# A change to a kernel

A Trainium2 kernel in Tile. Each change is traced through the code before it is run; then its result is given, and at the end why.

## The inputs

From the reference program:

~~~python
kernel_name = 'mk_macaron_d1_jaxref_r8_473f1d'
~~~

The reference program's inputs, by name, type and shape:

~~~text
L0_attn_x: float32 [8, 512, 128]
L0_attn_Wq: float32 [128, 1024]
L0_attn_Wk: float32 [128, 1024]
L0_attn_Wv: float32 [128, 1024]
L0_attn_Wb: float32 [128, 8]
L0_attn_Wa: float32 [128, 8]
L0_attn_Wo: float32 [1024, 128]
L0_attn_ln1_w: float32 [128]
L0_attn_ln1_b: float32 [128]
L0_attn_ln2_w: float32 [128]
L0_attn_ln2_b: float32 [128]
L0_attn_W1: float32 [128, 512]
L0_attn_b1: float32 [512]
L0_attn_W2: float32 [512, 128]
L0_attn_b2: float32 [128]
L0_ffn_w1_w: float32 [512, 128]
L0_ffn_w1_s: float32 [512]
L0_ffn_w2_w: float32 [512, 128]
L0_ffn_w2_s: float32 [512]
L0_ffn_h1_w: float32 [512, 512]
L0_ffn_h1_s: float32 [512]
L0_ffn_h2_w: float32 [512, 512]
L0_ffn_h2_s: float32 [512]
L0_ffn_w3_w: float32 [128, 512]
L0_ffn_w3_s: float32 [128]
~~~

## The kernel

This version passes the check below. Parts that the changes do not touch are left out, as marked.

~~~python
from contextlib import ExitStack
import concourse.bass as bass
import concourse.tile as tile
from concourse import mybir
from concourse.masks import make_identity
from concourse._compat import with_exitstack
F32 = mybir.dt.float32
F16 = mybir.dt.float16
I32 = mybir.dt.int32
AF = mybir.ActivationFunctionType
ALU = mybir.AluOpType
PSUM = bass.MemoryType.PSUM
DRAM = bass.MemoryType.DRAM
P = 128
NB, T, D = 8, 512, 128
V_S1, V_S2, V_H1, V_H2, V_L1W, V_L1B, V_L2W, V_L2B, V_B1 = 0, 4, 8, 12, 16, 17, 18, 19, 20
NVEC = 24
# ... lines 18 to 27 stand in the diff
class Ctx:
    pass
def bc4(ap):
    return ap.unsqueeze(2).to_broadcast([P, 4, P])
def flat(t):
    return t.rearrange("p a b -> p (a b)")
class Kern:
    def __init__(self, nc, tc, ctx, A, C, fast):
        self.nc, self.tc, self.A, self.C, self.fast = nc, tc, A, C, fast
        self.BF = BF_FAST if fast else BF_GEN
        ent = ctx.enter_context
        sfx = "f" if fast else "g"
        self.wp = wp = ent(tc.tile_pool(name="wp" + sfx, bufs=1))
        self.small = ent(tc.tile_pool(name="sm" + sfx, bufs=self.BF["small"]))
        self.pp = ent(tc.tile_pool(name="pp" + sfx, bufs=1, space=PSUM))
        self.dp = ent(tc.tile_pool(name="dp" + sfx, bufs=1, space=DRAM))
        self.x1d = [self.dp.tile([T, D], F32, tag=f"x1d{b}", name=f"x1d{b}") for b in range(NB)]
        self.zd = [self.dp.tile([T, D], F32, tag=f"zd{b}", name=f"zd{b}") for b in range(NB)]
        self.z2d = [self.dp.tile([T, D], F32, tag=f"z2d{b}", name=f"z2d{b}") for b in range(NB)]
        with tc.tile_pool(name="st" + sfx, bufs=2) as stage:
            self.load_weights(wp, stage)
        self.pk = ent(tc.tile_pool(name="pk" + sfx, bufs=1))
        dball = wp.tile([P, 2 * NDB, 4, P], F16, tag="dball", name="dball")
# ... lines 51 to 56 stand in the diff
        return self.pk.tile(shape or [P, 4, P], F16, tag=tag, name=name or tag, bufs=self.BF[tag])
    def ps(self, kind, name, shape=None):
        return self.pp.tile(shape or [P, 4, P], F32, tag="p" + kind, name=name, bufs=PSB[kind])
    def split16(self, src, hi, lo, scale, ehi, elo):
        nc = self.nc
        if ehi is nc.scalar:
            nc.scalar.activation(hi, src, AF.Copy, scale=scale)
        else:
            ehi.tensor_scalar(hi, src, scale, 0.0, ALU.mult, ALU.add)
        if scale == 1.0:
            elo.tensor_tensor(lo, src, hi, ALU.subtract)
        else:
            nc.vector.scalar_tensor_tensor(lo, src, scale, hi, ALU.mult, ALU.subtract)
    def load_weights(self, wp, stage):
        nc, A, C = self.nc, self.A, self.C
        def stg(ap, n):
            st = stage.tile([P, 2048], F32, tag="stage", name="stage")
# ... lines 74 to 78 left out
        self.F = {}
        for i, (n, ap, w) in enumerate((("w1", A["w1"], 512), ("w2", A["w2"], 512), ("h1", kpo("h1"), 2048),
                                        ("h2", kpo("h2"), 2048), ("w3", kpo("w3"), 512))):
            t = wp.tile([P, w], dt, tag="F" + n, name="F" + n)
# ... lines 83 to 91 left out
        def pair(n, ap, w):
            hi = wp.tile([P, w], F16, tag=n + "h", name=n + "h")
# ... lines 94 to 96 left out
        self.Wk = pair("Wk", A["Wk"], 1024)
        self.Wq = pair("Wq", A["Wq"], 1024)
        self.Wv = pair("Wv", A["Wv"], 1024)
        self.A1 = pair("W1", A["W1"], 512)
        self.A2 = tuple(t.rearrange("p (k o) -> p k o", k=4) for t in pair("W2", kpo("W2"), 512))
# ... lines 102 to 111 left out
        hs = HS if self.fast else 1.0
        self.sc = wp.tile([P, 12], F32, tag="sc", name="sc")
        vec = C.vec
        nc.vector.tensor_scalar(self.sc[:, 0:4], vec[:, V_S2 : V_S2 + 4], hs, None, ALU.mult)
        nc.vector.tensor_scalar(self.sc[:, 4:12], vec[:, V_H1 : V_H1 + 8], 1.0 / hs, None, ALU.mult)
        self.w3b = wp.tile([P, P], F32, tag="w3b", name="w3b")
# ... lines 118 to 121 left out
    def mm(self, ps, terms):
        seq = []
        for (wh, wl), (xh, xl) in terms:
            seq.append((wh, xh))
            if xl is not None:
                seq.append((wh, xl))
            if wl is not None:
                seq.append((wl, xh))
        for i, (w, x) in enumerate(seq):
            self.nc.tensor.matmul(ps, w, x, start=(i == 0), stop=(i == len(seq) - 1))
    def rsqrt(self, out, var, n, eps, tag, pool_eng):
        nc, small = self.nc, self.small
        h = small.tile([P, n], F32, tag=tag + "h", name="rs_h")
# ... lines 135 to 142 stand in the diff
                nc.gpsimd.tensor_tensor(u, y, y, ALU.mult)
                nc.gpsimd.tensor_tensor(u, u, h, ALU.mult)
                nc.gpsimd.tensor_scalar(u, u, -1.0, 1.5, ALU.mult, ALU.add)
# ... lines 146 to 244 stand in the diff
        yield
    def f_ln(self, f):
        f.z = self.t32("a", "fz")
        yield from self.layernorm(f.x, f.z)
    def f1_ln(self, f):
        f.x = self.t32("fx", "x")
        f.dst = self.x1d[f.b]
        self.nc.sync.dma_start(f.x, self.tok(self.A["x"][f.b]))
        yield
        yield from self.f_ln(f)
    def f2_ln(self, f):
        nc, b = self.nc, f.b
        f.dst = self.A["out"][b]
        z2 = self.t32("a", "z2f")
        nc.sync.dma_start(z2, self.tok(self.z2d[b]))
        x1 = f.x = self.t32("fx", "x1f")
        nc.sync.dma_start(x1, self.tok(self.x1d[b]))
        yield
        f.n = self.t32("a", "n2")
        yield from self.layernorm(z2, f.n)
        nc.gpsimd.tensor_tensor(x1, x1, z2, ALU.add)
# ... lines 266 to 308 stand in the diff
        nc, C, vec = self.nc, self.C, self.C.vec
        p = self.to_T(S.n32, "B")
        yield
        nT = self.t32("a", "nT", [P, 512])
# ... lines 313 to 342 stand in the diff
        yield
        S.bp = self.t32("bp", shape=[P, 4, 8])
        nc.vector.tensor_copy(S.bp, pbt)
# ... lines 346 to 356 stand in the diff
        for i, (n, w) in enumerate(seq):
# ... lines 358 to 407 stand in the diff
            if h % 2 == 1:
# ... lines 409 to 419 stand in the diff
        )
# ... lines 421 to 432 stand in the diff
        nc.vector.tensor_tensor_scan(flat(gam), flat(azB), flat(gam), 0.0, ALU.mult, ALU.add)
        yield
        pG = self.ps(kind, "pG")
        yield from self.prod_T(pG, G.kT, G.kT)
        G.L = L = self.t32("L")
        nc.vector.tensor_tensor(L, pG, gam, ALU.mult)
        yield
        for i in range(4):
            bs = slice(32 * i, 32 * i + 32)
# ... lines 442 to 463 stand in the diff
                    yield
                nc.gpsimd.tensor_tensor(G.qg, t32, G.gB, ALU.mult)
            else:
# ... lines 467 to 518 stand in the diff
        g0 = c * 8 + hg * 4
        for i in range(4):
            bs = slice(32 * i, 32 * i + 32)
            nc.sync.dma_start(Db[bs, :, bs], S.dd[g0 : g0 + 4, i, :, :].rearrange("h s t -> s h t"))
            nc.sync.dma_start(Dt[bs, :, bs], S.ddt[g0 : g0 + 4, i, :, :].rearrange("h s t -> s h t"))
# ... lines 524 to 533 stand in the diff
            pz = self.ps("T", "pz")
# ... lines 535 to 547 stand in the diff
            yield
    def stage_V(self, S, c):
        nc = self.nc
        for hg in range(2):
            ps = self.proj(S, c, hg, self.Wv)
# ... lines 553 to 571 stand in the diff
        nc.scalar.copy(R16, v)
        yield
        py = self.ps(f"L{hg}", "py")
        for h in range(4):
            nc.tensor.matmul(py[:, h, :], G.Z[:, h, :], R16[:, h, :], start=True, stop=True)
        yield
        Y0 = self.t16("Y0")
        nc.scalar.copy(Y0, py)
        yield
        pe = self.ps(f"L{hg}", "pe")
        for h in range(4):
            nc.tensor.matmul(pe[:, h, :], G.Lh[:, h, :], Y0[:, h, :], start=True, stop=False)
            nc.tensor.matmul(pe[:, h, :], G.Ll[:, h, :], Y0[:, h, :], start=False, stop=True)
        yield
        r16 = self.t16("r16")
        nc.vector.tensor_tensor(r16, v, pe, ALU.subtract)
# ... lines 588 to 633 stand in the diff
def run_all(*gens):
# ... lines 635 to 759 stand in the diff
    C = Ctx()
# ... lines 761 to 766 stand in the diff
        program(Kern(nc, tc, c2, A, C, True))
def layout(inp):
    import numpy as np
    g = lambda n: np.asarray(inp["L0_attn_" + n])
    f = lambda n: np.asarray(inp["L0_ffn_" + n])
    cols = lambda a: a.reshape(-1, P).T
    vec = np.concatenate(
        [cols(f("w1_s")), cols(f("w2_s")), cols(f("h1_s")), cols(f("h2_s")),
         cols(g("ln1_w")), cols(g("ln1_b")), cols(g("ln2_w")), cols(g("ln2_b")), cols(g("b1"))], axis=1)
    rows = np.stack([f("w3_s"), g("b2")])
    a = {"x": g("x"), "Wq": g("Wq"), "Wk": g("Wk"), "Wv": g("Wv"), "Wb": g("Wb"), "Wa": g("Wa"), "Wo": g("Wo"),
# ... lines 778 to 780 left out
def kernel(**inputs):
# ... lines 782 to 785 left out
    arrays, A = {}, {}
    for k, v in layout(inputs).items():
        arrays["in_" + k] = v
        A[k] = nc.dram_tensor("in_" + k, v.shape, mybir.dt.from_np(v.dtype), kind="ExternalInput").ap()
    A["out"] = nc.dram_tensor("out_0", (NB, T, D), F32, kind="ExternalOutput").ap()
# ... lines 791 to 794 left out
~~~

## The check

Each version is built for the chip and then run in the instruction-level simulator with its race detector on. The run must end, and the outputs must be finite and agree with the reference within bounds. A version can fail by a data race, a semaphore race, a deadlock, NaN or inf, wrong values, a read of memory that it has not written, or a refusal by the build. The simulator fills memory that was never written with NaN and refuses most reads of bytes that still belong to an earlier tile. Tile gives a tile its slot at its first write; tiles of one tag take their slots in the order in which the code first writes them, while other ready work may be reordered; a deadlock over slots is found when the kernel is built. The race detector takes semaphore waits and drains, with what follows from them, as order. Queue order serves between TensorE's matmuls and transposes, except in the row-tile case below; on another engine it does not order a compute instruction's write after an earlier compute instruction's read, whatever the distance. It also counts as data races, when nothing orders them, two engines on one PSUM bank and 32-partition quadrant, reads included; two matmuls from different row tiles of one tiling mode into one bank and quadrant; and two Pool instructions in which different Q7 cores both read or both write the same 16 partitions, the cores being counted from each operand's start partition. A wait on an engine's compute instruction covers its earlier compute instructions. Most reads of SBUF or PSUM bytes last written under another tensor's name are refused, padding included.

## Change 1, to the kernel above

~~~diff
--- before.py
+++ after.py
@@ -18,10 +18,10 @@
 WS = 256.0
 HS = 16.0
 NDB = 2
-KN = dict(qsq="act", ksq="act", rs="dve", qg="pool", gp="fp16", fhi="pool")
+KN = dict(qsq="act", ksq="act", rs="dve", qg="pool", gp="fp16", fhi="pool", flo="dve", npe=False, ype=False)
 BF_FAST = dict(n=2, bp=2, qk=6, a=3, bcB=2, gam=2, kT=1, L=2, kTh=3, kTl=3, v=2, N=1, Zt=2, Za=2, R16=2, Y0=2, r16=1,
-               YI=2, S=3, zs=1, PT=8, Lh=8, Ll=8, Kt=6, kg=6, qg=6, gc=6, Z=4,
-               fx=2, ft=3, fh=8, fl=8, small=2, dr=3)
+               LT=1, Dm=1, Dtmp=1, Y=2, S=3, zs=1, PT=8, Lh=8, Ll=8, Kt=6, kg=6, qg=6, gc=6, Z=4,
+               fx=2, ft=2, fh=8, fl=8, small=2, dr=3)
 BF_GEN = dict(BF_FAST)
 PSB = dict(F=3, L0=1, L1=1, B=2, T=1)
 TCARGS = {"schedule_with_timeline_sim": True}
@@ -51,6 +51,15 @@
         nc.gpsimd.memset(dball, 0.0)
         self.dbs = [(dball[:, 2 * i], dball[:, 2 * i + 1]) for i in range(NDB)]
         self.cnt = 0
+        self.group, self.before = None, []
+    def act(self, out, src, func, **kw):
+        ins = self.nc.scalar.activation(out, src, func, **kw).ins
+        if func != self.group:
+            self.group, self.before, self.now = func, getattr(self, "now", []), []
+        self.now.append(ins)
+        for i in self.before:
+            self.tc.add_manual_dep(ins, i.name, mybir.DependencyInfo(mybir.DependencyClass.NoSync, mybir.DependencyReason.DATA),
+                                   reason="one table at a time")
     def t32(self, tag, name=None, shape=None):
         return self.pk.tile(shape or [P, 4, P], F32, tag=tag, name=name or tag, bufs=self.BF[tag])
     def t16(self, tag, name=None, shape=None):
@@ -135,8 +144,10 @@
         u = small.tile([P, n], F32, tag=tag + "u", name="rs_u")
         y = small.tile([P, n], F32, tag=tag + "y", name="rs_y")
         nc.vector.tensor_scalar(h, var, 0.5, 0.5 * eps, ALU.mult, ALU.add)
+        yield
         magic = float(0x5F3759DF - (1 << 22))
         nc.vector.tensor_scalar(y.bitcast(I32), h.bitcast(I32), -0.5, magic, ALU.mult, ALU.add)
+        yield
         for it in range(3):
             o = out if it == 2 else y
             if pool_eng:
@@ -146,99 +157,124 @@
                 nc.gpsimd.tensor_tensor(o, u, y, ALU.mult)
             else:
                 nc.vector.tensor_tensor(u, y, y, ALU.mult)
+                yield
                 nc.vector.scalar_tensor_tensor(u, u, -1.0, h, ALU.mult, ALU.mult)
+                yield
                 nc.vector.scalar_tensor_tensor(o, u, 1.5, y, ALU.add, ALU.mult)
+            yield
     def layernorm(self, src, dst):
         nc, small = self.nc, self.small
         st = small.tile([P, 4, 6], F32, tag="ln_st", name="ln_st")
         mv = small.tile([P, 4, 2], F32, tag="ln_mv", name="ln_mv")
         for c in range(4):
             nc.vector.bn_stats(st[:, c, :], src[:, c, :])
+        yield
         for c in range(4):
             nc.vector.bn_aggr(mv[:, c, :], st[:, c, :])
+        yield
         rs = small.tile([P, 4], F32, tag="ln_rs", name="ln_rs")
-        self.rsqrt(rs, mv[:, :, 1], 4, 1e-5, "ln", False)
-        yield
+        yield from self.rsqrt(rs, mv[:, :, 1], 4, 1e-5, "ln", False)
         for c in range(4):
             nc.gpsimd.tensor_scalar(dst[:, c, :], src[:, c, :], mv[:, c, 0:1], rs[:, c : c + 1], ALU.subtract, ALU.mult)
         yield
     def tok(self, d):
         return d.rearrange("(c p) d -> p c d", p=P)
-    def hidden(self, src, scale):
-        nc = self.nc
-        if not self.fast:
-            return (src,)
-        hi = self.t16("fh", shape=[P, 512])
-        lo = self.t16("fl", shape=[P, 512])
-        e = {"pool": nc.gpsimd, "dve": nc.vector, "act": nc.scalar}[KN["fhi"]]
-        self.split16(src, hi, lo, scale, e, nc.vector)
-        return hi, lo
-    def hid32(self):
-        return self.t32("ft" if self.fast else "fh", "hf", [P, 512])
     def to_T(self, z, kind):
         p = self.ps(kind, "zT")
         for c in range(4):
             self.nc.tensor.transpose(p[:, c, :], z[:, c, :], self.C.ident)
         return flat(p)
+    def split(self, f, dst, n, scale):
+        nc = self.nc
+        for _ in range(n):
+            src = f.act.pop(0)
+            if not self.fast:
+                dst.append((src,))
+                yield
+                continue
+            hi, lo = self.t16("fh", shape=[P, 512]), self.t16("fl", shape=[P, 512])
+            if KN["fhi"] == "act":
+                nc.scalar.activation(hi, src, AF.Copy, scale=scale)
+            else:
+                nc.gpsimd.tensor_scalar(hi, src, scale, 0.0, ALU.mult, ALU.add)
+            dst.append((hi, lo))
+            yield
+            if KN["flo"] == "pool" and scale == 1.0:
+                nc.gpsimd.tensor_tensor(lo, src, hi, ALU.subtract)
+            elif scale == 1.0:
+                nc.vector.tensor_tensor(lo, src, hi, ALU.subtract)
+            else:
+                nc.vector.scalar_tensor_tensor(lo, src, scale, hi, ALU.mult, ALU.subtract)
+            yield
     def f_T(self, f):
-        nc = self.nc
-        p = self.to_T(f.z, "F")
-        yield
+        f.ps.append(self.to_T(f.z, "F"))
+        yield
+    def f_T_act(self, f):
+        p = f.ps.pop(0)
         if self.fast:
-            zh = self.t16("fh", "fzh", [P, 512])
-            zl = self.t16("fl", "fzl", [P, 512])
-            nc.scalar.copy(zh, p)
-            nc.vector.tensor_tensor(zl, p, zh, ALU.subtract)
+            zh, zl = self.t16("fh", "fzh", [P, 512]), self.t16("fl", "fzl", [P, 512])
             f.zT = (zh, zl)
+            self.nc.scalar.copy(zh, p)
+            yield
+            self.nc.vector.tensor_tensor(zl, p, zh, ALU.subtract)
         else:
             z32 = self.hid32()
-            nc.scalar.copy(z32, p)
             f.zT = (z32,)
-        yield
+            self.nc.scalar.copy(z32, p)
+        yield
+    def hid32(self):
+        return self.t32("ft" if self.fast else "fh", "hf", [P, 512])
     def f_gate(self, f):
-        nc, F, vec = self.nc, self.F, self.C.vec
-        f.hs = []
         for j in range(4):
             fs = slice(j * P, (j + 1) * P)
             pa, pb = flat(self.ps("F", "pa")), flat(self.ps("F", "pb"))
-            for w, pp in ((F["w1"], pa), (F["w2"], pb)):
+            f.ps.append((pa, pb))
+            for w, pp in ((self.F["w1"], pa), (self.F["w2"], pb)):
                 for i, x in enumerate(f.zT):
-                    nc.tensor.matmul(pp, w[:, fs], x, start=(i == 0), stop=(i == len(f.zT) - 1))
-            yield
+                    self.nc.tensor.matmul(pp, w[:, fs], x, start=(i == 0), stop=(i == len(f.zT) - 1))
+            yield
+    def f_gate_act(self, f):
+        nc = self.nc
+        for j in range(4):
+            pa, pb = f.ps.pop(0)
             si = self.t32("ft", "si", [P, 512])
-            nc.scalar.activation(si, pa, AF.Silu, scale=vec[:, V_S1 + j : V_S1 + j + 1])
+            self.act(si, pa, AF.Silu, scale=self.C.vec[:, V_S1 + j : V_S1 + j + 1])
+            yield
             hf = self.hid32()
+            f.act.append(hf)
             nc.vector.scalar_tensor_tensor(hf, pb, self.sc[:, j : j + 1], si, ALU.mult, ALU.mult)
             yield
-            f.hs.append(self.hidden(hf, 1.0))
-            yield
-    def f_h(self, f):
-        nc, F = self.nc, self.F
-        hs = f.hs
-        for w, o in ((F["h1"], 4), (F["h2"], 8)):
-            nh = []
-            for j in range(4):
-                pa = flat(self.ps("F", "pa"))
-                for k in range(4):
-                    for i, x in enumerate(hs[k]):
-                        nc.tensor.matmul(pa, w[:, k, j * P : (j + 1) * P], x, start=(k == 0 and i == 0),
-                                         stop=(k == 3 and i == len(hs[k]) - 1))
+    def f_h(self, f, l):
+        w, hs = self.F[("h1", "h2")[l]], f.lay[l]
+        for j in range(4):
+            pa = flat(self.ps("F", "pa"))
+            f.ps.append(pa)
+            for k in range(4):
+                for i, x in enumerate(hs[k]):
+                    self.nc.tensor.matmul(pa, w[:, k, j * P : (j + 1) * P], x, start=(k == 0 and i == 0),
+                                          stop=(k == 3 and i == len(hs[k]) - 1))
                 yield
-                hf = self.hid32()
-                nc.scalar.activation(hf, pa, AF.Gelu, scale=self.sc[:, o + j : o + j + 1])
-                yield
-                nh.append(self.hidden(hf, HS))
-                yield
-            hs = nh
+    def f_h_act(self, f, l):
+        for j in range(4):
+            hf = self.hid32()
+            f.act.append(hf)
+            o = 4 + 4 * l + j
+            self.act(hf, f.ps.pop(0), AF.Gelu, scale=self.sc[:, o : o + 1])
+            yield
+    def f_o(self, f):
+        hs = f.lay[2]
         po = self.ps("F", "po")
+        f.ps.append(po)
         for c in range(4):
             for k in range(4):
                 for i, x in enumerate(hs[k]):
-                    nc.tensor.matmul(po[:, c, :], x[:, c * P : (c + 1) * P], F["w3"][:, k, :], start=(k == 0 and i == 0),
-                                     stop=(k == 3 and i == len(hs[k]) - 1))
-            yield
+                    self.nc.tensor.matmul(po[:, c, :], x[:, c * P : (c + 1) * P], self.F["w3"][:, k, :],
+                                          start=(k == 0 and i == 0), stop=(k == 3 and i == len(hs[k]) - 1))
+            yield
+    def f_o_act(self, f):
+        nc = self.nc
         tmp = self.t32("ft", "fo")
-        nc.vector.tensor_tensor(tmp, po, self.w3b.unsqueeze(1).to_broadcast([P, 4, P]), ALU.mult)
+        nc.vector.tensor_tensor(tmp, f.ps.pop(0), self.w3b.unsqueeze(1).to_broadcast([P, 4, P]), ALU.mult)
         yield
         nc.gpsimd.tensor_tensor(f.x, f.x, tmp, ALU.add)
         nc.sync.dma_start(self.tok(f.dst), f.x)
@@ -266,43 +302,51 @@
         nc.gpsimd.tensor_tensor(x1, x1, self.b2b.unsqueeze(1).to_broadcast([P, 4, P]), ALU.add)
         yield
     def f2_w(self, f):
-        nc, vec = self.nc, self.C.vec
-        p = self.to_T(f.n, "F")
-        yield
-        nT = self.t32("ft", "nT", [P, 512])
-        nc.scalar.activation(nT, p, AF.Identity, bias=vec[:, V_L2B : V_L2B + 1], scale=vec[:, V_L2W : V_L2W + 1])
-        nh = self.t16("n16", "n2h", [P, 512]) if not self.fast else self.t16("fh", "n2h", [P, 512])
-        nl = self.t16("n16", "n2l", [P, 512]) if not self.fast else self.t16("fl", "n2l", [P, 512])
-        self.split16(nT, nh, nl, 1.0, nc.vector, nc.vector)
-        yield
-        hs = []
+        f.ps.append(self.to_T(f.n, "F"))
+        yield
         for j in range(4):
             pa = flat(self.ps("F", "pa"))
-            self.mm(pa, [(sl(self.A1, ALL, slice(j * P, (j + 1) * P)), (nh, nl))])
-            yield
+            f.ps.append(pa)
+            self.mm(pa, [(sl(self.A1, ALL, slice(j * P, (j + 1) * P)), f.n16)])
+            yield
+        po = self.ps("F", "po")
+        f.ps.append(po)
+        for c in range(4):
+            self.mm(po[:, c, :], [(sl(f.w[k], ALL, slice(c * P, (c + 1) * P)), sl(self.A2, ALL, k, ALL)) for k in range(4)])
+            yield
+    def f2_w_act(self, f):
+        nc, vec = self.nc, self.C.vec
+        nT = self.t32("ft", "nT", [P, 512])
+        nc.scalar.activation(nT, f.ps.pop(0), AF.Identity, bias=vec[:, V_L2B : V_L2B + 1], scale=vec[:, V_L2W : V_L2W + 1])
+        f.act.append(nT)
+        yield
+        for j in range(4):
             hf = self.t32("ft", "hf", [P, 512])
-            nc.scalar.activation(hf, pa, AF.Gelu, bias=vec[:, V_B1 + j : V_B1 + j + 1], scale=1.0 / WS)
-            yield
-            hi = self.t16("n16" if not self.fast else "fh", "a1h", [P, 512])
-            lo = self.t16("n16" if not self.fast else "fl", "a1l", [P, 512])
-            e = {"pool": nc.gpsimd, "dve": nc.vector, "act": nc.scalar}[KN["fhi"]]
-            self.split16(hf, hi, lo, HS, e, nc.vector)
-            hs.append((hi, lo))
-            yield
-        po = self.ps("F", "po")
-        for c in range(4):
-            self.mm(po[:, c, :], [(sl(hs[k], ALL, slice(c * P, (c + 1) * P)), sl(self.A2, ALL, k, ALL)) for k in range(4)])
-            yield
-        nc.vector.scalar_tensor_tensor(f.x, po, 1.0 / (WS * HS), f.x, ALU.mult, ALU.add)
-        yield
+            f.act.append(hf)
+            self.act(hf, f.ps.pop(0), AF.Gelu, bias=vec[:, V_B1 + j : V_B1 + j + 1], scale=1.0 / WS)
+            yield
+        nc.vector.scalar_tensor_tensor(f.x, f.ps.pop(0), 1.0 / (WS * HS), f.x, ALU.mult, ALU.add)
+        yield
+    def f2_w_split(self, f):
+        nc = self.nc
+        nT = f.act.pop(0)
+        nh, nl = self.t16("fh", "n2h", [P, 512]), self.t16("fl", "n2l", [P, 512])
+        f.n16 = (nh, nl)
+        nc.gpsimd.tensor_scalar(nh, nT, 1.0, 0.0, ALU.mult, ALU.add)
+        yield
+        nc.vector.tensor_tensor(nl, nT, nh, ALU.subtract)
+        yield
+        yield from self.split(f, f.w, 4, HS)
     def stage_A1(self, S):
         nc = self.nc
         b = S.b
         x1 = self.t32("a", "x1")
         nc.sync.dma_start(x1, self.tok(self.x1d[b]))
+        yield
         z = self.t32("a", "z")
         yield from self.layernorm(x1, z)
         nc.sync.dma_start(self.tok(self.zd[b]), z)
+        yield
         S.n32 = self.t32("a", "n")
         yield from self.layernorm(z, S.n32)
     def stage_A2(self, S):
@@ -313,30 +357,32 @@
         nc.scalar.activation(nT, p, AF.Identity, bias=vec[:, V_L1B : V_L1B + 1], scale=vec[:, V_L1W : V_L1W + 1])
         nhl = self.t16("n", "nhl", [P, 2, 512])
         nh, nl = nhl[:, 0], nhl[:, 1]
+        S.n = (nh, nl)
+        yield
         self.split16(nT, nh, nl, 1.0, nc.gpsimd, nc.gpsimd)
-        S.n = (nh, nl)
         yield
         pl = self.ps("B", "pl", [40, 512])
         self.mm(pl, [(self.Wg, S.n)])
         yield
         sg = self.t32("a", "sg", [40, 4, P])
         nc.scalar.activation(flat(sg), pl, AF.Tanh, scale=0.5 / WS)
+        yield
         nc.vector.tensor_scalar(sg, sg, 0.5, 0.5, ALU.mult, ALU.add)
         yield
         az = self.t32("a", "az", [40, 4, P])
         g = self.t32("a", "g", [40, 4, P])
         R = slice(32, 40)
-        nc.gpsimd.memset(g[R], 0.0)
+        nc.vector.memset(g[R], 0.0)
         nc.vector.tensor_copy(az[R], sg[R])
         nc.vector.tensor_copy(g[R, :, 0:1], sg[R, :, 0:1])
-        nc.gpsimd.memset(az[R, :, 0:1], 0.0)
-        yield
+        nc.vector.memset(az[R, :, 0:1], 0.0)
         nc.vector.tensor_tensor_scan(flat(g[R]), flat(az[R]), flat(g[R]), 0.0, ALU.mult, ALU.add)
         dt = lambda n, sh, dt: self.dp.tile(sh, dt, tag=n, name=n, bufs=self.BF["dr"])
         S.azd = dt("azd", [4, 8, P], F32)
         S.gd = dt("gd", [4, 8, P], F32)
         nc.sync.dma_start(S.azd.rearrange("c h t -> h c t"), az[R])
         nc.sync.dma_start(S.gd.rearrange("c h t -> h c t"), g[R])
+        yield
         pbt = self.ps("B", "pbt", [P, 4, 8])
         for c in range(4):
             nc.tensor.transpose(pbt[:, c, :], sg[0:8, c, :], C.ident[0:8, 0:8])
@@ -346,11 +392,9 @@
         S.ld = dt("ld", [32, 4, 32, 32], F32)
         S.dd = dt("dd", [32, 4, 32, 32], F16)
         S.ddt = dt("ddt", [32, 4, 32, 32], F16)
-        S.G, S.raw, S.St = {}, {}, {}
-        S.b2 = S.inv = False
         yield
     def proj(self, S, c, hg, W):
-        ps = flat(self.ps("B", "pproj"))
+        ps = flat(self.ps("F", "pproj"))
         ts = slice(c * P, (c + 1) * P)
         hs = slice(hg * 512, (hg + 1) * 512)
         seq = [(S.n[0], W[0]), (S.n[0], W[1]), (S.n[1], W[0])]
@@ -358,50 +402,53 @@
             self.nc.tensor.matmul(ps, n[:, ts], w[:, hs], start=(i == 0), stop=(i == 2))
         return ps
     def stage_B1(self, S, c, hg):
+        raw = S.raw[c, hg] = []
+        for W in (self.Wk, self.Wq):
+            ps = self.proj(S, c, hg, W)
+            yield
+            s = self.t32("qk")
+            raw.append(s)
+            self.act(flat(s), ps, AF.Silu, scale=1.0 / WS)
+            yield
+    def stage_B1n(self, S, c, hg):
         nc, small = self.nc, self.small
+        raw = S.raw[c, hg]
         ss = small.tile([P, 2, 4], F32, tag="ss", name="ss")
         rn = small.tile([P, 2, 4], F32, tag="rn", name="rn")
-        raw = []
-        for j, W in ((0, self.Wk), (1, self.Wq)):
-            ps = self.proj(S, c, hg, W)
-            yield
-            s = self.t32("qk")
-            nc.scalar.activation(flat(s), ps, AF.Silu, scale=1.0 / WS)
-            yield
+        for j in range(2):
             for h in range(4):
                 junk = small.tile([P, P], F16, tag="junk", name="junk", bufs=1)
                 acc = ss[:, j, h : h + 1]
+                s = raw[j][:, h, :]
                 if KN["ksq" if j == 0 else "qsq"] == "act":
-                    nc.scalar.activation(junk, s[:, h, :], AF.Square, accum_out=acc)
+                    nc.scalar.activation(junk, s, AF.Square, accum_out=acc)
                 else:
-                    nc.vector.tensor_tensor_reduce(junk, s[:, h, :], s[:, h, :], 1.0, 0.0, ALU.mult, ALU.add, acc)
+                    nc.vector.tensor_tensor_reduce(junk, s, s, 1.0, 0.0, ALU.mult, ALU.add, acc)
                 if h % 2 == 1:
                     yield
-            raw.append(s)
-        self.rsqrt(flat(rn), flat(ss), 8, 1e-6, "l2", KN["rs"] == "pool")
-        yield
+        yield from self.rsqrt(flat(rn), flat(ss), 8, 1e-6, "l2", KN["rs"] == "pool")
         for j in range(2):
             nc.gpsimd.tensor_tensor(raw[j], raw[j], bc4(rn[:, j, :]), ALU.mult)
             yield
-        S.raw[c, hg] = raw
     def heads_T(self, src, kind):
         ps = self.ps(kind, "pkT")
         for h in range(4):
             self.nc.tensor.transpose(ps[:, h, :], src[:, h, :], self.C.ident)
         return ps
-    def pair_T(self, ps):
+    def pair_T(self, ps, G, name):
         nc = self.nc
         if KN["gp"] == "fp16":
             th, tl = self.t16("kTh"), self.t16("kTl")
+            setattr(G, name, (th, tl))
             nc.scalar.copy(th, ps)
             yield
             nc.vector.tensor_tensor(tl, ps, th, ALU.subtract)
             yield
-            return th, tl
-        t32 = self.t32("kT")
-        nc.scalar.copy(t32, ps)
-        yield
-        return t32, None
+        else:
+            t32 = self.t32("kT")
+            setattr(G, name, (t32, None))
+            nc.scalar.copy(t32, ps)
+            yield
     def prod_T(self, ps, x, y):
         for h in range(4):
             self.mm(ps[:, h, :], [(sl(x, ALL, h, ALL), sl(y, ALL, h, ALL))])
@@ -409,11 +456,12 @@
                 yield
     def stage_B2k(self, S, c, hg, kind="B"):
         nc = self.nc
-        G = S.G[c, hg] = Ctx()
+        G = S.G[c, hg]
         h0 = hg * 4
         kn = S.raw[c, hg][0]
         azB = self.t32("bcB", "azB")
         nc.sync.dma_start(azB, S.azd[c : c + 1, h0 : h0 + 4, :].to_broadcast([P, 4, P]))
+        yield
         G.gam = gam = self.t32("gam")
         nc.gpsimd.affine_select(
             gam, bc4(S.bp[:, c, h0 : h0 + 4]), [[0, 4], [-1, P]], ALU.is_equal, 0.0, base=0, channel_multiplier=1
@@ -421,12 +469,14 @@
         yield
         ps = self.heads_T(kn, kind)
         yield
-        G.kT = yield from self.pair_T(ps)
+        yield from self.pair_T(ps, G, "kT")
         if c > 0:
             G.gB = self.t32("bcB", "gB")
             nc.sync.dma_start(G.gB, S.gd[c : c + 1, h0 : h0 + 4, :].to_broadcast([P, 4, P]))
+            yield
             G.kg = self.t32("kg")
             nc.vector.tensor_tensor(G.kg, ps, G.gB, ALU.mult)
+            yield
             G.gc = self.t32("gc", shape=[P, 4])
             nc.gpsimd.tensor_copy(G.gc, G.gB[:, :, 127])
             yield
@@ -442,22 +492,20 @@
             nc.sync.dma_start(
                 S.ld[c * 8 + h0 : c * 8 + h0 + 4, i, :, :].rearrange("h s t -> s h t"), L[bs, :, bs]
             )
+        yield
         nc.gpsimd.affine_select(L, L, [[0, 4], [-1, P]], ALU.not_equal, 1.0, base=0, channel_multiplier=1)
         yield
-        if c == 3 and hg == 1:
-            S.b2 = True
     def stage_B2q(self, S, c, hg, kind="B"):
         nc = self.nc
         G = S.G[c, hg]
-        gam, L = G.gam, G.L
         kn, qn = S.raw[c, hg]
         ps = self.heads_T(qn, kind)
         yield
-        qT = yield from self.pair_T(ps)
+        yield from self.pair_T(ps, G, "qT")
         if c > 0:
             G.qg = self.t32("qg")
             if KN["qg"] == "pool":
-                t32 = qT[0]
+                t32 = G.qT[0]
                 if KN["gp"] == "fp16":
                     t32 = self.t32("kT")
                     nc.scalar.copy(t32, ps)
@@ -467,52 +515,56 @@
                 nc.vector.tensor_tensor(G.qg, ps, G.gB, ALU.mult)
             yield
         pP = self.ps(kind, "pP")
-        yield from self.prod_T(pP, G.kT, qT)
+        yield from self.prod_T(pP, G.kT, G.qT)
         if c < 3:
             G.Kt = self.t32("Kt")
-            nc.gpsimd.tensor_tensor(G.Kt, kn, gam[:, :, 127:128].to_broadcast([P, 4, P]), ALU.mult)
+            nc.gpsimd.tensor_tensor(G.Kt, kn, G.gam[:, :, 127:128].to_broadcast([P, 4, P]), ALU.mult)
             yield
         G.PT = self.t32("PT")
-        nc.vector.tensor_tensor(G.PT, pP, gam, ALU.mult)
+        nc.vector.tensor_tensor(G.PT, pP, G.gam, ALU.mult)
         yield
         G.Lh = self.t16("Lh")
-        nc.scalar.copy(G.Lh, L)
+        nc.scalar.copy(G.Lh, G.L)
         yield
         G.Ll = self.t16("Ll")
-        nc.gpsimd.tensor_tensor(G.Ll, L, G.Lh, ALU.subtract)
-        yield
-    def stage_I(self, S):
-        nc = self.nc
-        assert S.b2
-        LT = self.t32("YI", "LT", [P, 32, 32])
-        nc.sync.dma_start(LT, S.ld.rearrange("g i s t -> (g i) s t"))
-        Dm = self.t32("YI", "Dm", [P, 32, 32])
+        nc.gpsimd.tensor_tensor(G.Ll, G.L, G.Lh, ALU.subtract)
+        yield
+    def stage_I(self, S, p):
+        nc = self.nc
+        us = slice(16 * p, 16 * p + 16)
+        LT = self.t32("LT", shape=[P, 32, 32])
+        for h in range(2):
+            nc.sync.dma_start(LT[64 * h : 64 * h + 64], S.ld[us].rearrange("g i s t -> (g i) s t"))
+        yield
+        Dm = self.t32("Dm", shape=[P, 32, 16])
         nc.gpsimd.memset(Dm, 0.0)
-        nc.gpsimd.memset(flat(Dm)[:, 0:1024:33], 1.0)
+        for h in range(2):
+            nc.gpsimd.memset(flat(Dm)[64 * h : 64 * h + 64, 256 * h : 256 * h + 256 : 17], 1.0)
         yield
         for s in range(31):
-            m, j = 31 - s, s + 1
-            tmp = self.pk.tile([P, 256], F32, tag="Dtmp", name="Dtmp", bufs=1)
-            tv = tmp[:, 0 : m * j].rearrange("p (a b) -> p a b", b=j)
+            m, j = 31 - s, min(s + 1, 16)
+            tv = self.t32("Dtmp", shape=[P, 256])[:, 0 : m * j].rearrange("p (a b) -> p a b", b=j)
             nc.vector.tensor_tensor(
                 tv,
                 LT[:, s, s + 1 : 32].unsqueeze(2).to_broadcast([P, m, j]),
                 Dm[:, s : s + 1, 0:j].to_broadcast([P, m, j]),
                 ALU.mult,
             )
+            yield
             nc.vector.tensor_tensor(Dm[:, s + 1 : 32, 0:j], Dm[:, s + 1 : 32, 0:j], tv, ALU.subtract)
             yield
-        D2 = self.t16("YI", "D2", [P, 2, 32, 32])
-        D16, DT16 = D2[:, 0], D2[:, 1]
+        D2 = self.t16("LT", "D2", [P, 2, 512])
+        D16 = D2[:, 0].rearrange("p (s t) -> p s t", t=16)
+        DT16 = D2[:, 1].rearrange("p (t s) -> p t s", s=32)
         nc.vector.tensor_copy(D16, Dm)
-        nc.sync.dma_start(S.dd.rearrange("g i s t -> (g i) s t"), D16)
-        nc.vector.tensor_copy(DT16, Dm.rearrange("p a b -> p b a"))
-        nc.sync.dma_start(S.ddt.rearrange("g i s t -> (g i) s t"), DT16)
-        S.inv = True
+        nc.vector.tensor_copy(DT16, Dm.rearrange("p s t -> p t s"))
+        for h in range(2):
+            ps, ts = slice(64 * h, 64 * h + 64), slice(16 * h, 16 * h + 16)
+            nc.sync.dma_start(S.dd[us].rearrange("g i s t -> (g i) s t")[:, :, ts], D16[ps])
+            nc.sync.dma_start(S.ddt[us].rearrange("g i t s -> (g i) t s")[:, ts, :], DT16[ps])
         yield
     def stage_T(self, S, c, hg):
         nc, C = self.nc, self.C
-        assert S.inv
         G = S.G[c, hg]
         Db, Dt = self.dbs[self.cnt % NDB]
         self.cnt += 1
@@ -524,10 +576,15 @@
         yield
         pm = self.ps("T", "pm")
         for h in range(4):
-            nc.tensor.matmul(pm[:, h, :], G.Lh[:, h, :], Db[:, h, :], start=True, stop=True)
+            nc.tensor.matmul(pm[:, h, :], G.Lh[:, h, :], Db[:, h, :], start=True, stop=not KN["npe"])
+            if KN["npe"]:
+                nc.tensor.matmul(pm[:, h, :], C.id16, C.nid16, start=False, stop=True)
         yield
         N = self.t16("N")
-        nc.vector.tensor_tensor(N, pm, C.ident.unsqueeze(1).to_broadcast([P, 4, P]), ALU.subtract)
+        if KN["npe"]:
+            nc.scalar.copy(N, pm)
+        else:
+            nc.vector.tensor_tensor(N, pm, C.ident.unsqueeze(1).to_broadcast([P, 4, P]), ALU.subtract)
         yield
         acc = U = Dt
         for it in range(3):
@@ -535,13 +592,14 @@
             for h in range(4):
                 nc.tensor.matmul(pz[:, h, :], N[:, h, :], U[:, h, :], start=True, stop=True)
             yield
+            if it > 0:
+                an = self.t16("Za")
+                nc.vector.tensor_tensor(an, acc, U, ALU.subtract if it == 1 else ALU.add)
+                acc = an
+                yield
             if it < 2:
                 U = self.t16("Zt")
                 nc.scalar.copy(U, pz)
-                yield
-                an = self.t16("Za")
-                nc.vector.tensor_tensor(an, acc, U, ALU.subtract if it == 0 else ALU.add)
-                acc = an
             else:
                 G.Z = self.t16("Z")
                 nc.vector.tensor_tensor(G.Z, acc, pz, ALU.subtract)
@@ -553,19 +611,20 @@
             yield
             v = self.t32("v")
             S.G[c, hg].v = v
-            nc.scalar.activation(flat(v), ps, AF.Silu, scale=1.0 / WS)
+            self.act(flat(v), ps, AF.Silu, scale=1.0 / WS)
             yield
     def stage_L(self, S, c, hg):
-        nc = self.nc
+        nc, C = self.nc, self.C
         G = S.G[c, hg]
         h0 = hg * 4
         S0 = S.St.get(hg)
-        v = G.v
         if c > 0:
             pr = self.ps(f"L{hg}", "pr")
             for h in range(4):
                 nc.tensor.matmul(pr[:, h, :], G.kg[:, h, :], S0[:, h, :], start=True, stop=True)
             yield
+        v = G.v
+        if c > 0:
             nc.vector.tensor_tensor(v, v, pr, ALU.subtract)
             yield
         R16 = self.t16("R16")
@@ -588,46 +647,56 @@
         yield
         pc = self.ps(f"L{hg}", "pc")
         for h in range(4):
-            nc.tensor.matmul(pc[:, h, :], G.Z[:, h, :], r16[:, h, :], start=True, stop=True)
-        yield
-        YO = self.t32("YI", "YO", [P, 8, P])
-        Y, o = YO[:, 0:4], YO[:, 4:8]
-        nc.vector.tensor_tensor(Y, pc, Y0, ALU.add)
+            nc.tensor.matmul(pc[:, h, :], G.Z[:, h, :], r16[:, h, :], start=True, stop=not KN["ype"])
+            if KN["ype"]:
+                nc.tensor.matmul(pc[:, h, :], C.id16, Y0[:, h, :], start=False, stop=True)
+        yield
+        G.Y, G.S0 = self.t32("Y"), S0
+        if KN["ype"]:
+            nc.scalar.copy(G.Y, pc)
+        else:
+            nc.vector.tensor_tensor(G.Y, pc, Y0, ALU.add)
         yield
         if c < 3:
             pS = self.ps(f"L{hg}", "pS")
             for h in range(4):
-                nc.tensor.matmul(pS[:, h, :], G.Kt[:, h, :], Y[:, h, :], start=True, stop=True)
+                nc.tensor.matmul(pS[:, h, :], G.Kt[:, h, :], G.Y[:, h, :], start=True, stop=True)
             yield
             Sn = self.t32("S")
+            S.St[hg] = Sn
             if c == 0:
                 nc.scalar.copy(Sn, pS)
             else:
                 nc.gpsimd.tensor_tensor(Sn, S0, bc4(G.gc), ALU.mult)
+                yield
                 nc.vector.tensor_tensor(Sn, pS, Sn, ALU.add)
-            S.St[hg] = Sn
-            yield
+            yield
+    def stage_O(self, S, c, hg):
+        nc = self.nc
+        G = S.G[c, hg]
+        h0 = hg * 4
         po = self.ps(f"L{hg}", "poT")
         for h in range(4):
             if c > 0:
-                nc.tensor.matmul(po[:, h, :], S0[:, h, :], G.qg[:, h, :], start=True, stop=False)
-            nc.tensor.matmul(po[:, h, :], Y[:, h, :], G.PT[:, h, :], start=(c == 0), stop=True)
-            if h % 2 == 1:
-                yield
+                nc.tensor.matmul(po[:, h, :], G.S0[:, h, :], G.qg[:, h, :], start=True, stop=False)
+            nc.tensor.matmul(po[:, h, :], G.Y[:, h, :], G.PT[:, h, :], start=(c == 0), stop=True)
+            yield
+        o = G.Y
         nc.scalar.copy(o, po)
         yield
         pw = self.ps(f"L{hg}", "pw", [P, P])
         for h in range(4):
             nc.tensor.matmul(pw, o[:, h, :], self.Wo[:, h0 + h, :], start=(h == 0), stop=(h == 3))
-        yield
+            if h % 2 == 1:
+                yield
         cs = slice(c * P, (c + 1) * P)
         if hg == 0:
-            S.z2 = self.t32("zs", "z2", [P, P])
-            nc.sync.dma_start(S.z2, self.zd[S.b][cs, :])
-        nc.vector.tensor_tensor(S.z2, pw, S.z2, ALU.add)
-        yield
+            S.z2[c] = self.t32("zs", "z2", [P, P])
+            nc.sync.dma_start(S.z2[c], self.zd[S.b][cs, :])
+        nc.vector.tensor_tensor(S.z2[c], pw, S.z2[c], ALU.add)
         if hg == 1:
-            nc.sync.dma_start(self.z2d[S.b][cs, :], S.z2)
+            nc.sync.dma_start(self.z2d[S.b][cs, :], S.z2[c])
+        yield
 def sl(pair, *idx):
     return tuple(None if p is None else p[idx] for p in pair)
 ALL = slice(None)
@@ -635,125 +704,108 @@
     for g in gens:
         for _ in g:
             pass
-class Mixer:
-    def __init__(self):
-        self.len = {"I": 33, "A": 12, "B1": 21, "V": 4, "T": 22}
-    def mix(self, streams):
-        live = [[k, g, a, b, 0, self.len.get(k, 40)] for k, g, a, b in streams]
-        while live:
-            x = min(live, key=lambda x: x[2] + (x[3] - x[2]) * x[4] / x[5])
-            try:
-                next(x[1])
-                x[4] += 1
-            except StopIteration:
-                self.len[x[0]] = max(x[4], 1)
-                live.remove(x)
-def weave(a, b, n):
-    for _ in a:
-        yield
-        for _ in range(n):
-            if next(b, b) is not b:
-                yield
-    yield from b
 def chain(*gens):
     for g in gens:
         yield from g
-W = dict(YB7=(0.0, 0.4), XB2=(0.0, 0.15), XI=(0.0, 0.5), XT=(0.75, 1.0), XV=(0.6, 0.9), XF=(0.0, 1.0),
-         YL0=(0.0, 0.75), YL1=(0.2, 0.95), YT=(0.2, 0.9), YV=(0.4, 0.8), YB1=(0.0, 0.9), YB2=(0.0, 0.6), YF=(0.3, 1.1),
-         YA1=(0.0, 1.0), YA2=(0.3, 0.8), YB3=(0.45, 1.0), YF1=(0.2, 0.8))
-FX = 0.8
-UB1 = ((0, 1), (2, 3), (4, 5, 6), (7,))
-class Part:
-    def __init__(self, gen, n):
-        self.gen, self.n, self.done = gen, n, 0
-    def upto(self, frac):
-        while self.done < frac * self.n:
-            try:
-                next(self.gen)
-            except StopIteration:
-                return
-            self.done += 1
-            yield
 def program(k):
-    mx = Mixer()
-    St = {}
+    St = []
     for b in range(NB):
-        St[b] = Ctx()
-        St[b].b = b
-        St[b].f1, St[b].f2 = Ctx(), Ctx()
-        St[b].f1.b = St[b].f2.b = b
-    b1 = lambda S, us: chain(*(k.stage_B1(S, u // 2, u % 2) for u in us))
-    b2k = lambda S, c, kind: chain(k.stage_B2k(S, c, 0, kind), k.stage_B2k(S, c, 1, kind))
-    b2q = lambda S, c, kind: chain(k.stage_B2q(S, c, 0, kind), k.stage_B2q(S, c, 1, kind))
-    b2u = lambda S, c, hg: chain(k.stage_B2k(S, c, hg), k.stage_B2q(S, c, hg))
-    b2 = lambda S, c: chain(b2u(S, c, 0), b2u(S, c, 1))
-    f1a = lambda b: chain(k.f1_ln(St[b].f1), k.f_T(St[b].f1))
-    f1b = lambda b: chain(k.f_gate(St[b].f1), k.f_h(St[b].f1))
-    def ffn(b1, b2):
-        f1 = St[b1].f1 if b1 < NB else None
-        f2 = St[b2].f2 if b2 >= 0 else None
-        if f1 and f2:
-            yield from weave(k.f_gate(f1), k.f2_ln(f2), 3)
-            yield from k.f2_w(f2)
-            yield from weave(k.f_h(f1), k.f_ln(f2), 2)
-        elif f1:
-            yield from chain(k.f_gate(f1), k.f_h(f1))
-        elif f2:
-            yield from chain(k.f2_ln(f2), k.f2_w(f2), k.f_ln(f2))
-        if f2:
-            yield from chain(k.f_T(f2), k.f_gate(f2), k.f_h(f2))
-    run_all(f1a(0), f1b(0), k.stage_A1(St[0]), k.stage_A2(St[0]), b1(St[0], (0, 1)))
-    f1 = Part(chain(f1a(1), f1b(1), k.stage_A1(St[1])) if NB > 1 else iter(()), 56)
-    for c in range(3):
-        mx.mix([
-            (("B2", c), b2(St[0], c), 0, 1),
-            ("B1", b1(St[0], (2 * c + 2, 2 * c + 3)), 0.15, 1.15),
-            (("Fp", c), f1.upto((c + 1) / 3 if c < 2 else 9), 0.1, 1.1),
-        ])
+        S = Ctx()
+        S.b = b
+        S.f1, S.f2 = Ctx(), Ctx()
+        for f in (S.f1, S.f2):
+            f.b, f.ps, f.act, f.w, f.lay = b, [], [], [], ([], [], [])
+        S.G = {(c, hg): Ctx() for c in range(4) for hg in range(2)}
+        S.raw, S.St, S.z2 = {}, {}, {}
+        St.append(S)
+    def both(stage, S, c):
+        for hg in range(2):
+            run_all(stage(S, c, hg))
+    def gate(f):
+        run_all(k.f_T(f), k.f_T_act(f))
+        pipe(k.f_gate(f), 1, k.f_gate_act(f), 2, k.split(f, f.lay[0], 4, 1.0))
+    def hid(f, l):
+        pipe(k.f_h(f, l), 4, k.f_h_act(f, l), 1, k.split(f, f.lay[l + 1], 4, HS))
+    def last(f):
+        run_all(k.f_o(f), k.f_o_act(f))
+    def f2w(f):
+        pe, ac, sp = k.f2_w(f), k.f2_w_act(f), k.f2_w_split(f)
+        for g, n in ((pe, 1), (ac, 1), (sp, 2)):
+            take(g, n)
+        for _ in range(4):
+            for g, n in ((pe, 1), (ac, 1), (sp, 2)):
+                take(g, n)
+        run_all(pe, ac, sp)
+    def first(f):
+        run_all(k.f1_ln(f))
+        gate(f)
+        hid(f, 0)
+        hid(f, 1)
+        last(f)
+    def at(b):
+        return St[b] if 0 <= b < NB else None
+    def step(b, c):
+        S, S1, S2, S3, R = at(b), at(b + 1), at(b + 2), at(b + 3), at(b - 1)
+        if S:
+            run_all(k.stage_V(S, c))
+        if S1:
+            both(k.stage_B1, S1, c)
+        f = {0: S2 and S2.f1, 2: R and R.f2}.get(c)
+        if f:
+            gate(f)
+        if S1:
+            both(k.stage_B1n, S1, c)
+        Sq, cq = (S1, c - 1) if c else (S, 3)
+        if Sq:
+            for hg in range(2):
+                run_all(k.stage_B2k(Sq, cq, hg), k.stage_B2q(Sq, cq, hg))
+            if cq % 2:
+                run_all(k.stage_I(Sq, cq // 2))
+        if S:
+            run_all(k.stage_L(S, c, 0), k.stage_L(S, c, 1), k.stage_O(S, c, 0), k.stage_O(S, c, 1))
+        St_, ct = (S, c + 1) if c < 3 else (S1, 0)
+        if St_:
+            both(k.stage_T, St_, ct)
+        if c == 0:
+            if R:
+                run_all(k.f2_ln(R.f2))
+            if S2:
+                hid(S2.f1, 0)
+        if c == 1:
+            if S2:
+                hid(S2.f1, 1)
+                last(S2.f1)
+            if R:
+                f2w(R.f2)
+                run_all(k.f_ln(R.f2))
+        if c == 2:
+            if R:
+                hid(R.f2, 0)
+            if S2:
+                run_all(k.stage_A1(S2), k.stage_A2(S2))
+        if c == 3:
+            if R:
+                hid(R.f2, 1)
+                last(R.f2)
+            if S3:
+                run_all(k.f1_ln(S3.f1))
+    for b in range(min(2, NB)):
+        first(St[b].f1)
+        run_all(k.stage_A1(St[b]), k.stage_A2(St[b]))
     if NB > 2:
-        run_all(f1a(2))
-    run_all(b2k(St[0], 3, "T"))
-    pend = b2q(St[0], 3, "T")
-    for b in range(NB):
-        S = St[b]
-        N = St.get(b + 1)
-        F = Part(ffn(b + 2, b - 1), 48 * (b + 2 < NB) + 74 * (b > 0))
-        x = [
-            ("I", k.stage_I(S), *W["XI"]),
-            ("V", k.stage_V(S, 0), *W["XV"]),
-            ("T", chain(k.stage_T(S, 0, 0), k.stage_T(S, 0, 1)), *W["XT"]),
-            (("FX", b + 2 < NB, b == 0), F.upto(FX), *W["XF"]),
-        ]
-        x.append(("B2x", pend, *W["XB2"]))
-        if b == 0 and N:
-            x.append(("A2", k.stage_A2(N), *W["YA2"]))
-        mx.mix(x)
+        run_all(k.f1_ln(St[2].f1))
+    for b in range(-1, NB + 1):
         for c in range(4):
-            y = [
-                (("L0", c), k.stage_L(S, c, 0), *W["YL0"]),
-                (("L1", c), k.stage_L(S, c, 1), *W["YL1"]),
-            ]
-            if c < 3:
-                y.append(("T", chain(k.stage_T(S, c + 1, 0), k.stage_T(S, c + 1, 1)), *W["YT"]))
-                y.append(("V", k.stage_V(S, c + 1), *W["YV"]))
-            if N:
-                y.append((("B1", c), b1(N, UB1[c]), *W["YB1" if c < 3 else "YB7"]))
-                if c > 0:
-                    y.append((("B2", c - 1), b2(N, c - 1), *W["YB2"]))
-                if c == 3:
-                    y.append(("B3", b2k(N, 3, "T"), *W["YB3"]))
-                    pend = b2q(N, 3, "T")
-            if b + 2 < NB:
-                if c == 2:
-                    y.append(("A1", k.stage_A1(St[b + 2]), *W["YA1"]))
-                if c == 3:
-                    y.append(("A2", k.stage_A2(St[b + 2]), *W["YA2"]))
-            if b + 3 < NB and c == 3:
-                y.append(("F1", f1a(b + 3), *W["YF1"]))
-            y.append((("FY", b + 2 < NB, b == 0, c), F.upto(FX + (1 - FX) * (c + 1) / 2 if c < 1 else 9), *W["YF"]))
-            mx.mix(y)
-    f = St[NB - 1].f2
-    run_all(k.f2_ln(f), k.f2_w(f), k.f_ln(f), k.f_T(f), k.f_gate(f), k.f_h(f))
+            step(b, c)
+def take(g, n):
+    for _ in range(n):
+        next(g, None)
+def pipe(a, n, b, m, c):
+    for _ in range(4):
+        take(a, n)
+        take(b, m)
+        take(c, 2)
+    run_all(a, b, c)
 @with_exitstack
 def macaron_kernel(ctx: ExitStack, tc: tile.TileContext, A):
     nc = tc.nc
@@ -761,6 +813,12 @@
     const = ctx.enter_context(tc.tile_pool(name="const", bufs=1))
     C.ident = const.tile([P, P], F32, tag="ident", name="ident")
     make_identity(nc, C.ident)
+    if KN["npe"] or KN["ype"]:
+        C.id16 = const.tile([P, P], F16, tag="id16", name="id16")
+        nc.vector.tensor_copy(C.id16, C.ident)
+    if KN["npe"]:
+        C.nid16 = const.tile([P, P], F16, tag="nid16", name="nid16")
+        nc.vector.tensor_scalar(C.nid16, C.ident, -1.0, None, ALU.mult)
     C.vec = const.tile([P, NVEC], F32, tag="vec", name="vec")
     nc.sync.dma_start(C.vec, A["vec"])
     with ExitStack() as c2:
~~~

### Trace

1. The hunks in order.
- Constants: `flo`, `npe`, `ype` added to `KN`. `YI` is replaced by `LT=1, Dm=1, Dtmp=1, Y=2`, and `ft` goes from 3 to 2.
- `act` helper: NoSync edges between ScalarE function groups.
- `rsqrt` and `layernorm`: only yields are added.
- FFN: split into PE, activation and split generators over lists `f.ps`, `f.act`, `f.lay`, `f.w`. Tags `fh`, `fl`, `ft` and PSUM `pF` (3).
- A1 and A2: more yields, and two memsets move to VectorE.
- `proj`: moves from `pB` to `pF`. B1 splits into B1 and B1n (`qk`, 6).
- B2k and B2q: results are stored on `G`.
- `stage_I`: half a block at a time, `[P, 32, 16]`.
- `stage_T`: series order changed. `stage_L` loses its output part to `stage_O` (`Y`, `S`, `zs`).
- Driver: the mixer is replaced by `step(b, c)` for b from -1 to NB.

2. Space. `YI` held 2 x 4096 B. Now `LT` is 4096, `Dm` 2048 and `Y` 2 x 2048, which makes 10240 B. `ft` gives back 2048 B, and `Dtmp` stays at 1024 B. The net change is zero, so space is not the question.

3. `stage_I` indices. `flat(Dm)` has 512 elements. For h=0, `0:256:17` gives 16 elements with s=t. For h=1, `256:512:17` starts at row 16, column 0, which is global column 16. `j = min(s + 1, 16)`: s=0 gives m=31, j=1. s=15 gives 16 x 16 = 256, exactly `Dtmp`. s=30 gives 1 x 16. For h=1 with s<16 the row is zero, so the extra products are harmless. The DMAs write columns `ts` of `dd` and rows `ts` of `ddt`, and the two halves together cover all 32. The inverse is complete before a T stage reads it: pair 0 is done at c=2 of the previous step, T(S1,0) comes at c=3, pair 1 is done at c=0 and T(S,2) comes at c=1.

4. Do the two strided Pool memsets on `Dm` race with the full one? The one at partition 64 runs on cores counted from 64, so different cores write partitions 64-127. The Trainium skill's GPSIMD Engine Reference says consecutive Pool instructions are no barrier between cores and that a semaphore wait is needed. The write-after-write is on one tile, which the tracker sees. Whether the wait is emitted is not visible in the printed lines, so a small doubt remains.

5. `stage_T` series. At it=0 no sum is taken and U1 = N·Dt. At it=1, `an = acc - U` gives Dt - U1, then U2. At it=2, `an` adds U2 and Z subtracts U3. This is the old series. `Zt` and `Za` need two slots each.

6. `S` has 3 slots. During L(c,1) the old S of both groups and the new S of group 0 are live, so Sn of group 1 waits for O(c,0). O(c,0) needs `Y`, `PT`, `qg` and `pL0`, none of which depends on group 1's Sn. Reordering of ready work resolves it.

7. `qk` has 6 slots. B1(S1,c) writes four tiles while the four of c-1 await B2. The last two wait for B2(c-1,0), which uses `pB` and not `pF`. Its slots check out. At c=1, `Kt` has 4 live plus 2 new against 6. `PT` and `Lh` have 6 plus 2 against 8. At c=2, `kg` has 4 plus 2 against 6. No cycle arises there.

8. The driver's first trips. The prologue is `for b in range(min(2, NB)): first(St[b].f1)` followed by A1 and A2. Blocks 0 and 1 therefore finish gate, hid 0, hid 1 and last. Then `for b in range(-1, NB + 1)` calls `step(-1, 0)`, with `S1 = at(0)` and `S2 = at(b + 2)` = St[1]. Is St[1].f1 processed twice? `f = {0: S2 and S2.f1, ...}.get(c)` gives St[1].f1 at c=0, and `gate(f)` runs again. After it come `hid(S2.f1, 0)` at c=0, and `hid(S2.f1, 1)` with `last(S2.f1)` at c=1. No line guards this.

9. What the second pass reads. `gate` calls `k.split(f, f.lay[0], 4, 1.0)`, which appends, so `f.lay[0]` then has 8 entries. `f_h` takes `hs = f.lay[l]` and reads `hs[k]` for k in 0..3, which are the tiles of the first pass. The second `hid(f, 0)` thus reads the first-pass lay[0], the second `hid(f, 1)` reads first-pass lay[1], and `f_o` reads first-pass lay[2]. A tile is released only after all its accessors, so these twelve (hi, lo) pairs stay alive past the prologue.

10. Slots of `fh` (8) and `fl` (8) in `first(St[1].f1)`. `zh` takes one and goes free after the first gate, because the second gate makes its own. lay[0] takes 4 and must stay for the second `hid(f, 0)`. lay[1] takes 4 and must stay for the second `hid(f, 1)`. All 8 slots are now held. The first write of lay[2][0].hi, in the first `hid(f, 1)`, needs a ninth.

11. Can reordering free one? Releasing lay[0] needs the second-pass `f_h` matmuls, which write `pF` tiles. First writes within tag `pF` follow code order, and the first-pass `po` of `f_o` lies before them. The first matmul of `po` reads `hs[0]` of lay[2], the very tile waiting for a slot. The chain is: lay[2] hi waits for release of lay[0]; that waits for the second-pass `pa`; that waits behind first-pass `po`; and `po` waits for lay[2]. This is a closed cycle, independent of engine choice or timing.

12. Other traces of the same repetition. `f.z` of St[1] is read again by `f_T`, which holds one of the three `a` slots while A2 of blocks 0 and 1 wants `sg`, `az` and `g` live together. First-pass A2(St[1]) then has only two slots for three tiles, a second cycle. `f.x` would also get its FFN result added twice, which would be wrong values if the build got that far.

13. Weighing. Steps 9 to 11 give a slot cycle certain on every schedule, found when the kernel is built, and so before any simulated race, such as the doubt in step 4, or value error. The forecast is a deadlock over the `fh`/`fl` slots while the kernel is built.

Verdict before the run: it deadlocks (chance of passing: 4 in 100).

### Result

The version deadlocked.

~~~text
DeadlockException: Deadlock detected!
Tile Dm_2585 (needed by I-2586, InstMemset from kernel.py::540) is waiting for a slot of tag 'Dm' (without tag= or offset=, a tile's tag is its name) of pool 'pkf' (bufs=1); all of that tag's slots are held by Dm_1704.
Tile x_2233 (needed by I-2234, InstDMACopy from kernel.py::288) is waiting for a slot of tag 'fx' of pool 'pkf' (bufs=2); all of that tag's slots are held by x_532, x_887.
Tile z2_3257 (needed by I-3258, InstDMACopy from kernel.py::695) is waiting for a slot of tag 'zs' of pool 'pkf' (bufs=1); all of that tag's slots are held by z2_2768.
Tile gam_1551 (needed by I-1552, InstTensorScalarAffineSelect from kernel.py::466) is waiting for a slot of tag 'gam' (without tag= or offset=, a tile's tag is its name) of pool 'pkf' (bufs=2); all of that tag's slots are held by gam_1230, gam_1296.
Tile azB_1625 (needed by I-1626, InstDMACopy from kernel.py::463) is waiting for a slot of tag 'bcB' of pool 'pkf' (bufs=2); all of that tag's slots are held by azB_1549, gB_1562.
Tile fh_700 (needed by I-702, InstTensorScalarPtr from kernel.py::199) is waiting for a slot of tag 'fh' (without tag= or offset=, a tile's tag is its name) of pool 'pkf' (bufs=8); all of that tag's slots are held by fh_583, fh_597, fh_611, fh_625, fh_640, fh_655, fh_670, fh_685.
Tile hf_728 (needed by I-729, InstActivation from kernel.py::56) is waiting for a slot of tag 'ft' of pool 'pkf' (bufs=2); all of that tag's slots are held by hf_698, hf_713.
If the tiles on a line above must be live at the same time, raise bufs= for their tag or give some of them another tag.
  line 849, in kernel: with _tile.TileContext(nc) as tc:
~~~

## Trying a fix

Steps 8 to 11 found it: fh_700, bufs=8, is the high half of lay[2][0], while fh_583 to fh_625 are lay[0] and fh_640 to fh_685 lay[1]. The repair must run each block's first FFN once; tag fx shows block 2's norm duplicated too: x_887, then x_2233.

~~~diff
--- before.py
+++ after.py
@@ -790,9 +790,8 @@
             if S3:
                 run_all(k.f1_ln(S3.f1))
-    for b in range(min(2, NB)):
-        first(St[b].f1)
-        run_all(k.stage_A1(St[b]), k.stage_A2(St[b]))
-    if NB > 2:
-        run_all(k.f1_ln(St[2].f1))
+    first(St[0].f1)
+    run_all(k.stage_A1(St[0]), k.stage_A2(St[0]))
+    if NB > 1:
+        run_all(k.f1_ln(St[1].f1))
     for b in range(-1, NB + 1):
         for c in range(4):
~~~

The prologue now leaves step(-1, c) just what it needs: block 0 complete and block 1 normalised. Steps gate block 1 and normalise block 2 once each. In steady state PT and Lh peak at 8, Kt and kg at 6, fx at 2; late n, qk and S slots wait on work outside their own cycle. No space is added. The partition-64 memset on Dm remains the main risk, along with a hidden ordering fault. Chance of passing: 73 in 100.

The patched version passed the check.

The run confirms the repair: with each block's first FFN run once, the build and simulation finish; the patched version was not run on a chip. The patch cures the fault and gives up no planned overlap, as `step` keeps its stages. Guards on the `S2` and `S3` calls in the first trips would be another place. The patch also stops block 1's A1 and A2 from being run twice, in the prologue and in `step(-1, 2)`. The run did not test this or the `f1_ln` line apart from the loop's removal.

## Why change 1 failed

Two rules meet: tiles of one tag are first written in code order, and a tile keeps its slot until its last access. Before the change, the prologue and the mixer gave each block's FFN parts once, and `f_gate` began with `f.hs = []`, so no list carried an earlier pass's tiles. `hs = f.lay[l]` can stay, since each list is now filled once.

On a chip. The build stops while the instructions are being ordered, so no program exists and nothing reaches a chip.

The trace in hindsight. The forecast was right, by the true cause. Steps 8 to 11 decided it.

Step 12 is false twice. "A2 of blocks 0 and 1": block 0's A2 precedes block 1's `fz`, so only block 1's is concerned. "a second cycle": the second `f_T` needs `fz` and a `pF` slot, not block 1's A2. Without the `fh` cycle it could run and free the `a` slot. The message lists no wait on tag `a`. The double addition to `f.x` is real in the code but was not run, and the patched version lacks it.

Step 5 is false on `Zt`: at it=1 the matmuls and `an` read U1 before the copy writes U2, so one slot would do within a group. `Za` does need two, since the second `an` reads the first. This has no part in the deadlock.

Step 4's doubt about the `Dm` memsets is not settled by the deadlock. The patched version keeps them, and the simulator's race detector reports nothing.

To carry over. When a software pipeline gets a new prologue, list for its first step (here b = -1) which block each stage index names, and check that the prologue has not already run that stage. Where lists are appended to and read by fixed indices from the front, a repeated stage rereads the old tiles and keeps their slots.
